# A change to a kernel

A Trainium2 kernel in raw Bass. Each change is traced through the code before it is run; then its result is given, and at the end why.

## The inputs

From the reference program:

~~~python
kernel_name = 'mk_seq_preln_d1_jaxref_r8_3cba2c'
~~~

The reference program's inputs, by name, type and shape:

~~~text
L0_attn_x: float32 [8, 1024, 128]
L0_attn_W_in: float32 [512, 128]
L0_attn_conv_w: float32 [256, 1, 4]
L0_attn_conv_b: float32 [256]
L0_attn_W_x: float32 [32, 256]
L0_attn_W_dt: float32 [16, 256]
L0_attn_b_dt: float32 [16]
L0_attn_A_log: float32 [16]
L0_attn_D: float32 [256]
L0_attn_W_out: float32 [128, 256]
L0_ffn_sW1: float32 [1, 128, 512]
L0_ffn_sb1: float32 [1, 512]
L0_ffn_sW2: float32 [1, 512, 128]
L0_ffn_sb2: float32 [1, 128]
L0_ffn_rW1: float32 [15, 128, 256]
L0_ffn_rb1: float32 [15, 256]
L0_ffn_rW2: float32 [15, 256, 128]
L0_ffn_rb2: float32 [15, 128]
L0_ffn_gW: float32 [128, 15]
L0_ffn_gb: float32 [15]
~~~

## The kernel

This version passes the check below. Parts that the changes do not touch are left out, as marked.

~~~python
from contextlib import ExitStack
import concourse.bass as bass
from concourse import mybir
FP32 = mybir.dt.float32
BF16 = mybir.dt.bfloat16
U32 = mybir.dt.uint32
I32 = mybir.dt.int32
ALU = mybir.AluOpType
ACT = mybir.ActivationFunctionType
AX = mybir.AxisListType
P = 128
NB = 8
L = 1024
C = L // P
N = 16
E = 256
EH = E // P
LV = 7
CG = 4
G = C // CG
HALF = P // 2
EPS = 1e-5
K_PARTS = [0, 0, 1, 1, 0, 2]
Q_PARTS = [0, 1, 0, 1, 2, 0]
NCMB = len(K_PARTS)
KR = NCMB * N
NX = 15
NE = 16
TOPK = 3
F = 256
FH = F // P
NWE = F + FH + P + FH * P
FS = 512
TOK = NB * L
REG = TOK + P
XW_ = P + 1
UN = 8
NT = -(-(TOK * TOPK // P + NX) // UN) * UN
SPARE = NT - TOK * TOPK // P
SKIP = 30000.0
QD = 4
QB = 512
NQ = TOK // QB
NQE = 6
class Tile:
    def __init__(self, i, c, un):
        self.i, self.c, self.un = i, c, un
    def at(self, per, k):
        return self.i * (self.un * per) + (self.c * per + k)
    def uses(self, bufs, per):
        return self.i * (self.un // bufs * per) + (self.c // bufs + 1) * per
    def next(self, d=1):
        return Tile(self.i, self.c + d, self.un)
    def prior(self, bufs, per):
        return self.i * (self.un // bufs * per) + self.c // bufs * per
    def index(self):
        return self.i * self.un + self.c
    def pair(self):
        return self.i * (self.un // 2) + self.c // 2, self.c % 2
def j_at(j):
    at = j.index()
    return slice(at, at + 1) if isinstance(at, int) else bass.ds(at, 1)
def every(eng, prologue, step, count, un):
    prologue()
    for c in range(un):
        step(Tile(0, c, un), 0)
    with eng.Fori(0, (count - 2 * un) // un) as i:
        for c in range(un, 2 * un):
            step(Tile(i, c, un), 0)
    for c in range(count - un, count):
        step(Tile(0, c, un), count - c)
class Batch:
    def __init__(self, i, c):
        self.i, self.c = i, c
    def at(self, per, k):
        return self.i * (2 * per) + (self.c * per + k)
    def uses(self, per):
        return self.i * per + (self.c // 2 + 1) * per
    @property
    def par(self):
        return self.c % 2
    def next(self, d=1):
        return Batch(self.i, self.c + d)
    def index(self):
        return self.i * 2 + self.c
def wait(eng, sem, value):
    if isinstance(value, int) and value <= 0:
        return
    eng.wait_ge(sem, value)
def wait_all(eng, *waits):
    ready = [(s, v if isinstance(v, int) else eng.snap(v)) for s, v in waits]
    for s, v in ready:
        wait(eng, s, v)
def build(nc, d, out):
    ctx, first, second = ExitStack(), ExitStack(), ExitStack()
    with ctx:
        stack = [ctx]
        def sb(name, shape, dt=FP32):
            return stack[0].enter_context(nc.sbuf_tensor(name, shape, dt))
        def pb(name, shape, dt=FP32):
            return ctx.enter_context(nc.psum_tensor(name, shape, dt))
        def sem(name):
            return ctx.enter_context(nc.semaphore(name))
        ident = sb("ident", [P, P]); GK = sb("GK", [P, NB, TOPK, C])
        TROW = sb("TROW", [1, NT], I32); TEXP = sb("TEXP", [1, NT], I32); TTAIL = sb("TTAIL", [1, NE], I32)
        gt = sb("gt", [1, 16]); zt = sb("zt", [P, XW_]); gtp = sb("gtp", [1, 10]); mh1 = sb("mh1", [1, 1])
        stack[0] = first
        XL = [sb(f"XL{k}", [P, C, P]) for k in range(2)]
        XN = sb("XN", [P, C, P]); XT = sb("XT", [P, L]); CA = sb("CA", [P, EH, L])
        U = [sb("U0", [P, EH, L])]; ZS = [sb("ZS0", [P, EH, L])]
        UT = [sb(f"UT{k}", [P, C, E]) for k in range(2)]
        QM = [sb(f"QM{k}", [P, C, P]) for k in range(2)]
        DG = [sb(f"DG{k}", [P, CG, P]) for k in range(G)]
        MT = [sb(f"MT{k}", [P, CG, P]) for k in range(G)]
        XQ = sb("XQ", [KR, C, LV * HALF], BF16); W = sb("W", [P, C * C * N])
# ... lines 116 to 123 left out
        XR = [sb(f"XR{k}", [P, C, P]) for k in range(2)]
        ST = sb("ST", [P, C, 6]); MV = sb("MV", [P, C, 2]); VE = sb("VE", [P, C]); RS = sb("RS", [P, C])
        U.append(sb("U1", [P, EH, L])); ZS.append(sb("ZS1", [P, EH, L]))
        D0 = sb("D0", [P, C, N]); AB = sb("AB", [P, C, N]); LN1 = sb("LN1", [P, C, N]); DEL = sb("DEL", [P, C, N])
        GG = sb("GG", [P, C, N]); DB = sb("DB", [P, C, N]); CT = sb("CT", [P, C, N]); TM = sb("TM", [P, C, N]); M0 = sb("M0", [P, C])
        KE = sb("KE", [P, 2, C, N]); EX = sb("EX", [P, LV + 1, P])
        X = sb("X", [P, LV, P]); R = sb("R", [P, LV, P]); PT = sb("PT", [P, 3, LV * P], BF16); PTQ = sb("PTQ", [P, 3, LV * HALF], BF16)
        QF = sb("QF", [P, P])
        XK = sb("XK", [KR, C, LV * P], BF16)
        HB = sb("HB", [P, E]); X1 = sb("X1", [P, C, P])
        XWB = [sb(f"XW{k}", [P, TOPK, C, XW_]) for k in range(2)]; ACC = sb("ACC", [P, C, P]); X2T = sb("X2T", [P, L]); IDR = sb("IDR", [P, TOPK, C])
        LG = sb("LG", [P, C, NE]); MX = sb("MX", [P, C, 8]); IX = sb("IX", [P, C, 8], U32); IXF = sb("IXF", [P, TOPK, C])
        DT = sb("DT", [P, C, NE + TOPK]); SE = sb("SE", [P, C]); RC = sb("RC", [P, C])
        OH = sb("OH", [P, TOPK, C, NE]); MKS = sb("MKS", [P, C, NE]); BT = sb("BT", [P, C + 1, NE]); PM_ = sb("PM_", [P, C, NE])
        PF = sb("PF", [P, TOPK, C]); PU = sb("PU", [P, TOPK, C], U32)
        CN = sb("CN", [1, 6, NE]); CI = sb("CI", [1, NE], I32)
        TF = R[0:1].rearrange("p l f -> p (l f)")[:, 0:4 * NT].rearrange("p (k n) -> p k n", k=4)
        stack[0] = second
        first.close()
        WE = sb("WE", [P, NX, NWE])
        SW1 = sb("SW1", [P, FS]); SB1 = sb("SB1", [P, FS // P]); SW2 = sb("SW2", [P, FS // P, P])
        XQB = [sb(f"XQB{k}", [P, QB]) for k in range(QD)]; HS = [sb(f"HS{k}", [P, FS // P, QB]) for k in range(2)]
        YSH = sb("YSH", [P, NQ, QB // P, P])
        XS = [sb(f"XS{k}", [P, XW_]) for k in range(UN)]; ID = [sb(f"ID{k}", [P, 1], U32) for k in range(UN)]
        WS = [sb(f"WS{k}", [P, NWE]) for k in range(UN)]; XTT = [sb(f"XTT{k}", [P, P]) for k in range(4)]
        HT = [sb(f"HT{k}", [P, FH, P]) for k in range(4)]; YT = [sb(f"YT{k}", [P, P]) for k in range(UN)]
        AQ = [sb(f"AQ{k}", [P, QB // P, P]) for k in range(QD)]
        YQ = [sb(f"YQ{k}", [P, TOPK, QB // P, P]) for k in range(QD)]
        OQ = [sb(f"OQ{k}", [P, QB // P, P]) for k in range(2)]
        second.close()
        stack[0] = ctx
        WD = [pb(f"WD{k}", [P, 1024]) for k in range(2)]
        SM = pb("SM", [P, 512]); PA = pb("PA", [P, CG, P]); PM = [pb(f"PM{k}", [P, 2, CG, HALF]) for k in range(2)]
        dk = nc.dram_tensor("dk", [3, C, N, LV * P], BF16)
        dq = nc.dram_tensor("dq", [3, C, N, LV * HALF], BF16)
        dx2t = nc.dram_tensor("dx2t", [P, NB, L], FP32)
        dacc = nc.dram_tensor("dacc", [NB, C, P, P], FP32)
        dslot = nc.dram_tensor("dslot", [NX * REG + SPARE * P, XW_], FP32)
        dy = nc.dram_tensor("dy", [TOPK * TOK, P], FP32)
        d_st, d_sc, d_z, d_tail = sem("d_stored"), sem("d_dispatched"), sem("d_spare"), sem("d_tails")
        p_x2t, p_lg, p_rk = sem("pe_x2t"), sem("pe_logits"), sem("pe_ranks")
        a_xc, a_x2t, a_ex, a_end = sem("act_xcopies"), sem("act_x2t"), sem("act_gates"), sem("act_end")
        v_ve2, v_xw, v_ids, v_lg, v_mk, v_pos, v_tab, v_zt = [sem("dve_" + x) for x in "var2 xw ids logits masks slots tables zt".split()]
# ... lines 167 to 174 left out
        p_s1, p_s2, a_s, v_q = sem("pe_shared_hidden"), sem("pe_shared"), sem("act_shared"), sem("dve_combined")
# ... lines 176 to 179 left out
        (p_xnt, p_xi, p_z, p_bcd, p_ut, p_dec, p_lv, p_hb, p_a, p_m, p_y, p_out) = [
            sem("pe_" + s) for s in "xnt xi z bcd ut dec lv hb a m y out".split()]
        (a_k, a_xt, a_c0, a_z, a_u, a_hb, a_ut, a_sp, a_ln, a_ke, a_e, a_h, a_m) = [
            sem("act_" + s) for s in "const xt c0 z u hb ut sp ln ke e hi mid".split()]
        (v_k, v_ln, v_ve, v_conv, v_ab, v_g, v_m0, v_w, v_x, v_r, v_l, v_m, v_gate, v_x1, v_c) = [
            sem("dve_" + s) for s in "const ln var conv ab g m0 w x rest lo merge gate x1 chain".split()]
        g_rs, g_dg, g_qm, g_gate, g_c = [sem("pool_" + s) for s in "rstd diag qm gate chain".split()]
        n_const = 0
        xv = d["x"].rearrange("b (t p) e -> b p t e", p=P)
        ov = out.rearrange("b (t p) e -> b p t e", p=P)
        def t_slot(j):
            o = j.c % 2 * 512
            return WD[0][:, o:o + P]
        def h_slot(j, h):
            k = j.c % 4
            bank = WD[1][:, k * 512:(k + 1) * 512] if k < 2 else SM[:] if k == 2 else PA[:].rearrange("p c t -> p (c t)")
            return bank[:, h * P:(h + 1) * P]
        def s_slot(f):
            return WD[1][:, f * 512:(f + 1) * 512] if f < 2 else PM[f - 2][:].rearrange("p a c t -> p (a c t)")
        def o_slot(j):
            return PM[j.c % 2][:].rearrange("p a c t -> p (a c t)")[:, 0:P]
        block = ctx.enter_context(nc.Block())
        def steps(eng, prologue, step):
            prologue(Batch(0, 0))
            for b in (0, 1):
                step(Batch(0, b))
            with eng.Fori(0, (NB - 4) // 2) as i:
                step(Batch(i, 2))
                step(Batch(i, 3))
            for b in (NB - 2, NB - 1, NB):
                step(Batch(0, b))
        def has(b):
            if not isinstance(b.i, int):
                return True, True, True
            return b.c < NB - 1, b.c < NB, b.c > 0
        SLOT = {"xnt": 0, "out": 1, "xi0": 0, "xi1": 1, "z0": 0, "z1": 1, "ua": 0, "ub": 1, "x2t": 0, "y0": 1, "lg": 0, "lv": 1,
                "rk": 0, "y1": 1}
        consts = [(ident, "ident"), (onesm, "onesm"), (tlv, "tlv"), (tend, "tend"), (msk, "msk"), (rowmask, "rowmask"),
                  (w_in, "w_in"), (conv_w, "conv_w"), (conv_b, "conv_b"), (w_bcd, "w_bcd"), (bdt, "bdt"), (alog, "alog"),
                  (dcol, "dcol"), (w_out, "w_out"), (gw, "gw"), (gb, "gb"), (sb2, "sb2"), (iota, "iota"), (idc, "idc"),
                  (ereg, "ereg"), (tri, "tri"), (tilei, "tilei")]
        NCONST = 16 * len(consts)
        @block.sync
        def _(sp):
            sp.dma_start(XL[0][:], xv[0]).then_inc(d_x[0], 16)
            for tile, name in consts:
                sp.dma_start(tile[:], d[name]).then_inc(d_c, 16)
            sp.dma_start(XL[1][:], xv[1]).then_inc(d_x[1], 16)
            def parts(n):
                fresh, merged, landed = n.at(1, 1), n.at(4, 0), n.at(32, 32)
                if not isinstance(n.i, int):
                    fresh, merged, landed = sp.snap(fresh), sp.snap(merged), sp.snap(landed)
                wait(sp, p_m, merged)
                sp.wait_ge(v_l, fresh)
                sp.dma_start(dk.ap().rearrange("q c n f -> (c n) q f"), PT[:]).then_inc(d_w, 16)
                sp.dma_start(dq.ap().rearrange("q c n f -> (c n) q f"), PTQ[:]).then_inc(d_w, 16)
                sp.wait_ge(d_w, landed)
                for k in range(NCMB):
                    sp.dma_start(XK[k * N:(k + 1) * N], dk[K_PARTS[k]].rearrange("c n f -> n c f")).then_inc(d_r, 16)
                    sp.dma_start(XQ[k * N:(k + 1) * N], dq[Q_PARTS[k]].rearrange("c n f -> n c f")).then_inc(d_r, 16)
            def number(b):
                return b.index() if isinstance(b.i, int) else sp.snap(b.index())
            def load(b):
                at = number(b.next(2))
                sp.wait_ge(v_ln, b.at(1, 1))
                sp.dma_start(XL[b.par][:], xv[at]).then_inc(d_x[b.par], 16)
            def residual(b):
                at = number(b)
                wait(sp, v_x1, b.at(1, -1))
                sp.dma_start(XR[b.par][:], xv[at]).then_inc(d_xr[b.par], 16)
            def store(m):
                at = number(m)
                sp.wait_ge(a_x2t, m.at(1, 1))
                sp.dma_start(dx2t[:, at, :], X2T[:]).then_inc(d_st, 16)
            def store_acc(b):
                at = number(b)
                sp.wait_ge(g_acc, b.at(1, 1))
                sp.dma_start(dacc[at].rearrange("c p e -> p c e"), ACC[:]).then_inc(d_ac, 16)
            def expert_weights():
                sp.wait_ge(v_ln, NB)
                sp.wait_ge(p_xnt, NB)
                sp.wait_ge(p_z, 2 * NB)
                sp.wait_ge(a_u, 2 * NB)
                sp.wait_ge(v_gated, 2 * (NB - 1))
                sp.wait_ge(p_out, NB - 1)
                sp.dma_start(WE[:], d["we"]).then_inc(d_e, 16)
            def shared_in(q):
                b, c = q.pair()
                wait(sp, p_s1, q.at(FS // P, FS // P * (1 - QD)))
                sp.dma_start(XQB[q.c % QD][:], dx2t[:, b, c * QB:(c + 1) * QB]).then_inc(d_q[q.c % QD], 16)
            def shared_start():
                sp.wait_ge(p_y, 2 * NB)
                for tile, name in ((SW1, "sw1"), (SB1, "sb1"), (SW2, "sw2")):
                    sp.dma_start(tile[:], d[name]).then_inc(d_sw, 16)
                sp.wait_ge(d_st, 16 * -(-NQE // 2))
                for c in range(QD):
                    shared_in(Tile(0, c, QD))
# ... lines 277 to 291 left out
            def prologue(b):
                sp.wait_ge(v_zt, 1)
                for k in range(SPARE):
                    sp.dma_start(dslot[NX * REG + k * P:NX * REG + (k + 1) * P], zt[:]).then_inc(d_z, 16)
                parts(b)
                load(b)
# ... lines 298 to 312 left out
            def rows(j):
                at = sp.value_load(TROW[0:1, j_at(j)], min_val=0, max_val=NX * REG + SPARE * P - P)
                wait(sp, a_id, j.at(1, 1 - UN))
                sp.dma_start(XS[j.c % UN][:], dslot[bass.ds(at, P)]).then_inc(d_xs[j.c % UN], 16)
            every(sp, lambda: None, lambda j, left: rows(j), NT, UN)
            def sums_in(q):
                b, c = q.pair()
                wait(sp, g_sum, q.at(1, 1 - QD))
                sp.dma_start(AQ[q.c % QD][:], dacc[b, c * 4:c * 4 + 4].rearrange("c p e -> p c e")).then_inc(d_aq[q.c % QD], 16)
            def results_in(q):
                b, c = q.pair()
                k = q.c % QD
                ts = slice(c * 4, c * 4 + 4)
                wait(sp, v_q, q.at(1, 1 - QD))
                for r in range(TOPK):
                    src = dy.ap().rearrange("(k b c p) e -> k b p c e", k=TOPK, b=NB, p=P)[r, b, :, ts]
                    sp.dma_start(YQ[k][:, r], src).then_inc(d_qy[k], 16)
            def block_out(q):
                b, c = q.pair()
                sp.wait_ge(v_q, q.at(1, 1))
                sp.dma_start(ov[b, :, c * 4:c * 4 + 4], OQ[q.c % 2][:]).then_inc(d_o2[q.c % 2], 16)
# ... lines 334 to 352 left out
        def _(g):
# ... lines 354 to 356 left out
            def rstd(n):
                g.wait_ge(v_ve, n.at(1, 1))
                g.tensor_tensor(RS[:], VE[:], mhalf[:], ALU.pow).then_inc(g_rs, 1)
            def rstd2(b):
                g.wait_ge(v_ve2, b.at(1, 1))
                g.tensor_tensor(RS[:], VE[:], mhalf[:], ALU.pow).then_inc(g_rs2, 1)
            def diag(n):
                g.wait_ge(v_m0, n.at(1, 1))
                wait(g, v_m, n.at(2, 0))
                for k in range(G):
                    g.tensor_tensor(DG[k][:], ident[:].unsqueeze(1).broadcast_to([P, CG, P]),
                                    M0[:, k * CG:(k + 1) * CG].unsqueeze(2).broadcast_to([P, CG, P]), ALU.mult).then_inc(g_dg, 1)
            def qmask(n):
                g.wait_ge(v_x, n.at(1, 1))
                wait(g, p_y, n.at(2, -2))
                g.tensor_tensor(QM[n.par][:], QF[:].unsqueeze(1).broadcast_to([P, C, P]),
                                rowmask[:].unsqueeze(2).broadcast_to([P, C, P]), ALU.mult).then_inc(g_qm, 1)
            def acc(b):
                XW = XWB[b.par]
                g.wait_ge(v_xw, b.at(1, 1))
                wait(g, d_ac, b.at(16, 0))
                g.tensor_tensor(ACC[:], X1[:], XW[:, 0, :, 0:P], ALU.add).then_inc(g_c2, 1)
                g.wait_ge(g_c2, b.at(1, 1))
                g.tensor_tensor(ACC[:], ACC[:], sb2[:].unsqueeze(1).broadcast_to([P, C, P]), ALU.add).then_inc(g_acc, 1)
            def dispatch(m, choices):
                XW = XWB[m.par]
                if choices[0] == 0:
                    g.wait_ge(v_pos, m.at(1, 1))
                    g.wait_ge(a_xc, m.at(2, 2))
                    g.wait_ge(v_ids, m.at(1, 1))
                    g.tensor_tensor(gtp[:, m.par:m.par + 1], mh1[:], mh1[:], ALU.add)
                for k in choices:
                    for t in range(C):
                        g.indirect_dma_start(dslot.ap(), bass.IndirectOffsetOnAxis(ap=PU[:, k, t:t + 1], axis=0), XW[:, k, t, :], None).then_inc(d_sc, 16)
            def prologue(b):
                rstd(b)
                g.wait_ge(d_c, NCONST)
                rstd(b.next()); diag(b); qmask(b)
# ... lines 395 to 415 left out
            def result(j, left):
                g.wait_ge(v_y, j.at(1, 1))
                g.wait_ge(a_id, j.at(1, 1))
                wait(g, g_s, j.at(1, 0))
                g.tensor_tensor(gtp[:, 2:3], mh1[:], mh1[:], ALU.add).then_inc(g_s, 1)
                g.indirect_dma_start(dy.ap(), bass.IndirectOffsetOnAxis(ap=ID[j.c % UN][:, 0:1], axis=0), YT[j.c % UN][:], None,
                                     bounds_check=TOPK * TOK - 1, oob_is_err=False).then_inc(d_ys[j.c % UN], 16)
            every(g, lambda: None, result, NT, UN)
            def add_up(q, left):
                g.wait_ge(a_ysh, q.at(1, 1))
                g.wait_ge(d_aq[q.c % QD], q.uses(QD, 16))
                g.tensor_tensor(YSH[:, q.index()], YSH[:, q.index()], AQ[q.c % QD][:], ALU.add).then_inc(g_sum, 1)
# ... lines 428 to 431 left out
        def _(a):
            a.wait_ge(d_c, NCONST)
            a.activation(aneg[:], alog[:], ACT.Exp).then_inc(a_k, 1)
            def wide(sl):
                return WD[sl]
            def front(n, s0):
                a.wait_ge(p_xnt, n.at(1, 1))
                wait(a, p_z, n.at(2, 0))
                a.activation(XT[:], WD[s0][:], ACT.Copy).then_inc(a_xt, 1)
                for h in range(EH):
                    a.wait_ge(p_xi, n.at(2, h + 1))
                    wait(a, a_u, n.at(2, 0))
                    a.activation(CA[:, h], WD[SLOT[f"xi{h}"]][:], ACT.Identity, scale=conv_w[:, h, 3:4], bias=conv_b[:, h:h + 1]).then_inc(a_c0, 1)
            def hb(b):
                a.wait_ge(p_hb, b.at(1, 1))
                wait(a, p_y, b.at(2, 0))
                a.activation(HB[:], SM[:, 0:E], ACT.Copy).then_inc(a_hb, 1)
            def silus(n, s0):
                for h in range(EH):
                    a.wait_ge(v_conv, n.at(2, h + 1))
                    wait(a, p_out, n.at(1, -1))
                    a.activation(U[n.par][:, h], CA[:, h], ACT.Silu).then_inc(a_u, 1)
                for h in range(EH):
                    a.wait_ge(p_z, n.at(2, h + 1))
                    wait(a, v_gated, n.at(2, -2))
                    a.activation(ZS[n.par][:, h], WD[SLOT[f"z{h}"]][:], ACT.Silu).then_inc(a_z, 1)
            def ut(n, s5):
                for h in range(2):
                    a.wait_ge(p_ut, n.at(2, h + 1))
                    wait(a, p_y, n.at(2, -2))
                    a.activation(UT[n.par][:, 4 * h:4 * h + 4, :], WD[(s5 + h) % 2][:].rearrange("p (t e) -> p t e", e=E), ACT.Copy).then_inc(a_ut, 1)
            def soft(n):
                a.wait_ge(v_ab, n.at(1, 1))
                a.activation(AB[:], AB[:], ACT.Exp, scale=-1.0).then_inc(a_sp, 1)
                a.wait_ge(a_sp, n.at(1, 1))
                wait(a, v_g, n.at(1, 0))
                a.activation(LN1[:], AB[:], ACT.Ln, bias=1.0).then_inc(a_ln, 1)
            def expo(n, s8):
                a.wait_ge(p_dec, n.at(1, 1))
                wait(a, v_w, n.at(1, 0))
                a.activation(KE[:], SM[:, 0:2 * C * N].rearrange("p (a c n) -> p a c n", a=2, n=N), ACT.Exp).then_inc(a_ke, 1)
                a.wait_ge(p_lv, n.at(1, 1))
                wait(a, v_x, n.at(1, 0))
                a.activation(EX[:], WD[s8][:].rearrange("p (l t) -> p l t", t=P), ACT.Exp).then_inc(a_e, 1)
            def split(n):
                a.wait_ge(v_x, n.at(1, 1))
                wait(a, d_w, n.at(32, 0))
                a.activation(PT[:, 0], X[:].rearrange("p l t -> p (l t)"), ACT.Copy).then_inc(a_h, 1)
                a.wait_ge(v_r, n.at(1, 1))
                a.activation(PT[:, 1], R[:].rearrange("p l t -> p (l t)"), ACT.Copy).then_inc(a_m, 1)
            def copies(b):
                XW = XWB[b.par]
                a.wait_ge(v_xw, b.at(1, 1))
                for k in (1, 2):
                    a.activation(XW[:, k, :, 0:P], XW[:, 0, :, 0:P], ACT.Copy).then_inc(a_xc, 1)
            def x2t(m):
                a.wait_ge(p_x2t, m.at(1, 1))
                wait(a, p_lg, m.at(1, 0))
                wait(a, d_st, m.at(16, 0))
                a.activation(X2T[:], WD[SLOT["x2t"]][:], ACT.Copy).then_inc(a_x2t, 1)
            def gates(m):
                a.wait_ge(v_lg, m.at(1, 1))
                a.activation(DT[:], DT[:], ACT.Exp).then_inc(a_ex, 1)
            def prologue(b):
                front(b, 0); silus(b, 0); ut(b, SLOT["ua"]); soft(b); expo(b, SLOT["lv"]); split(b)
# ... lines 497 to 520 left out
            def shared(q):
                for f in range(FS // P):
                    a.wait_ge(p_s1, q.at(4, f + 1))
                    if f == 0:
                        wait(a, p_s2, q.at(1, -1))
                    a.activation(HS[q.c % 2][:, f], s_slot(f), ACT.Gelu, bias=SB1[:, f:f + 1]).then_inc(a_s, 1)
            def kept(q, left):
                if left != 1:
                    shared(q.next())
                a.wait_ge(p_s2, q.at(1, 1))
                a.activation(YSH[:, q.c], PA[:], ACT.Copy).then_inc(a_ysh, 1)
# ... lines 532 to 535 left out
            def turned(j):
                a.wait_ge(p_t, j.at(1, 1))
                wait(a, p_1, j.at(1, -3))
                a.activation(XTT[j.c % 4][:], t_slot(j), ACT.Copy).then_inc(a_tt, 1)
            def hidden(j, left):
                a.wait_ge(p_1, j.at(1, 1))
                wait(a, p_2, j.at(1, -3))
                for h in range(FH):
                    x = a.activation(HT[j.c % 4][:, h], h_slot(j, h), ACT.Gelu, bias=WS[j.c % UN][:, F + h:F + h + 1])
                x.then_inc(a_g, 1)
                a.wait_ge(d_xs[j.c % UN], j.uses(UN, 16))
                wait(a, d_ys[j.c % UN], j.prior(UN, 16))
                a.activation(ID[j.c % UN][:], XS[j.c % UN][:, P:], ACT.Copy).then_inc(a_id, 1)
                if not left or left > 3:
                    turned(j.next(3))
            def first_tiles():
                for c in range(3):
                    turned(Tile(0, c, UN))
# ... lines 554 to 558 left out
        def _(v):
            chain = {"done": 0, "loop": None, "base": 0, "k": 0}
            gates_ = [0]
            def link(ins, b=None):
                ins.then_inc(v_c, 1)
                chain["k"] += 1
                v.wait_ge(v_c, chain["done"] + chain["k"] if chain["loop"] is None else chain["loop"].at(NCH, chain["base"] + chain["k"]))
            def step_over():
                v.memset(gt[:, gates_[0] % 16:gates_[0] % 16 + 1], 0.0)
                gates_[0] += 1
            def ln(n):
                v.wait_ge(d_x[n.par], n.uses(16))
                for t in range(C):
                    x = v.bn_stats(ST[:, t], XL[n.par][:, t])
                link(x)
                step_over()
                for t in range(C):
                    x = v.bn_aggr(MV[:, t], ST[:, t])
                link(x)
                wait(v, g_rs, n.at(1, 0))
                v.tensor_scalar(VE[:], MV[:, :, 1], EPS, None, ALU.add).then_inc(v_ve, 1)
            def ln_apply(n):
                v.wait_ge(g_rs, n.at(1, 1))
                wait(v, p_xnt, n.at(1, 0))
                for t in range(C):
                    x = v.tensor_scalar(XN[:, t], XL[n.par][:, t], MV[:, t, 0:1], RS[:, t:t + 1], ALU.subtract, ALU.mult)
                x.then_inc(v_ln, 1)
            def conv(n, h):
                if True:
                    ps = WD[SLOT[f"xi{h}"]]
                    v.wait_ge(a_c0, n.at(2, h + 1))
                    for k in (2, 1, 0):
                        j = 3 - k
                        x = v.scalar_tensor_tensor(CA[:, h, j:], ps[:, 0:L - j], conv_w[:, h, k:k + 1], CA[:, h, j:], ALU.mult, ALU.add)
                        if k:
                            link(x)
                    x.then_inc(v_conv, 1)
            def merge(b, k):
# ... lines 597 to 600 left out
                for l in (3, 2, 1, 0):
# ... lines 602 to 610 left out
                    if l:
                        link(x)
                x.then_inc(v_m, 1)
            def tok_a(n):
                sm = SM[:, 0:C * 3 * N].rearrange("p (c k n) -> p c k n", k=3, n=N)
                v.wait_ge(p_bcd, n.at(1, 1))
                link(v.tensor_tensor(D0[:], sm[:, :, 0], bdt[:].unsqueeze(1).broadcast_to([P, C, N]), ALU.add))
                wait(v, a_ln, n.at(1, 0))
                v.scalar_tensor_tensor(AB[:], D0[:], -1.0, D0[:], ALU.mult, ALU.max).then_inc(v_ab, 1)
            def tok_b(n):
                sm = SM[:, 0:C * 3 * N].rearrange("p (c k n) -> p c k n", k=3, n=N)
                v.wait_ge(a_ln, n.at(1, 1))
                link(v.scalar_tensor_tensor(DEL[:], D0[:], 0.0, LN1[:], ALU.max, ALU.add))
                wait(v, p_lv, n.at(1, 0))
                v.tensor_tensor(GG[:], DEL[:], aneg2[:].unsqueeze(1).broadcast_to([P, C, N]), ALU.mult)
                v.tensor_tensor(DB[:], DEL[:], sm[:, :, 1], ALU.mult)
                v.tensor_copy(CT[:], sm[:, :, 2]).then_inc(v_g, 1)
                v.wait_ge(v_g, n.at(1, 1))
                link(v.tensor_tensor(TM[:], DB[:], CT[:], ALU.mult))
                wait(v, g_dg, n.at(2, 0))
                v.tensor_reduce(M0[:], TM[:], AX.X, ALU.add).then_inc(v_m0, 1)
            def gate(b, k, s):
                v.wait_ge(p_y, b.at(2, k + 1))
                sl = slice(k * 512, k * 512 + 512)
                GT = U[b.par]
                for h in range(EH):
                    x = v.scalar_tensor_tensor(GT[:, h, sl], U[b.par][:, h, sl], dcol[:, h:h + 1], WD[s][:, h * 512:(h + 1) * 512], ALU.mult, ALU.add)
                x.then_inc(v_gate, 1)
            def gate_z(b, k):
                sl = slice(k * 512, k * 512 + 512)
                GT = U[b.par]
                v.wait_ge(v_gate, b.at(2, k + 1))
                v.tensor_tensor(GT[:, :, sl], GT[:, :, sl], ZS[b.par][:, :, sl], ALU.mult).then_inc(v_gated, 1)
            def facs(n):
# ... lines 645 to 653 left out
                x.then_inc(v_w, 1)
                v.wait_ge(a_e, n.at(1, 1))
                wait(v, a_h, n.at(1, 0))
                dbt, ct = SM[:, 2 * P:3 * P], SM[:, 3 * P:4 * P]
# ... lines 658 to 664 left out
            def split_middle(n):
                v.wait_ge(a_h, n.at(1, 1))
                v.tensor_tensor(R[:].rearrange("p l t -> p (l t)"), X[:].rearrange("p l t -> p (l t)"), PT[:, 0], ALU.subtract).then_inc(v_r, 1)
            def split_low(n):
                v.wait_ge(a_m, n.at(1, 1))
                link(v.tensor_tensor(PT[:, 2], R[:].rearrange("p l t -> p (l t)"), PT[:, 1], ALU.subtract))
                for l in range(LV):
                    src = PT[:, :, l * P:(l + 1) * P].rearrange("p q (k a j) -> p q k a j", a=2, j=1 << l)[:, :, :, 1]
                    x = v.tensor_copy(PTQ[:, :, l * HALF:(l + 1) * HALF].rearrange("p q (k j) -> p q k j", j=1 << l), src)
                x.then_inc(v_l, 1)
            def x1(b, s):
                v.wait_ge(p_out, b.at(1, 1))
                v.wait_ge(d_xr[b.par], b.uses(16))
                wait(v, g_acc, b.at(1, 0))
                v.tensor_tensor(X1[:], WD[s][:].rearrange("p (t e) -> p t e", e=P), XR[b.par][:], ALU.add).then_inc(v_x1, 1)
            def ln2(b):
                v.wait_ge(v_x1, b.at(1, 1))
                step_over()
                for t in range(C):
                    x = v.bn_stats(ST[:, t], X1[:, t])
                link(x)
                step_over()
                for t in range(C):
                    x = v.bn_aggr(MV[:, t], ST[:, t])
                link(x)
                v.tensor_scalar(VE[:], MV[:, :, 1], EPS, None, ALU.add).then_inc(v_ve2, 1)
            def ln2_apply(b):
                XW = XWB[b.par]
                v.wait_ge(g_rs2, b.at(1, 1))
                wait(v, d_sc, b.at(16 * TOPK * C, -16 * TOPK * C))
                for t in range(C):
                    x = v.tensor_scalar(XW[:, 0, t, 0:P], X1[:, t], MV[:, t, 0:1], RS[:, t:t + 1], ALU.subtract, ALU.mult)
                x.then_inc(v_xw, 1)
                v.tensor_copy(XW[:, :, :, P], IDR[:]).then_inc(v_ids, 1)
                v.wait_ge(v_ids, b.at(1, 1))
                link(v.tensor_scalar(IDR[:], IDR[:], float(L), None, ALU.add))
            def top(m):
                v.wait_ge(p_lg, m.at(1, 1))
                wait(v, v_pos, m.at(1, 0))
                link(v.tensor_tensor(LG[:], WD[SLOT["lg"]][:, 0:C * NE].rearrange("p (c e) -> p c e", e=NE),
                                     gb[:].unsqueeze(1).broadcast_to([P, C, NE]), ALU.add))
                step_over()
                for t in range(C):
# ... lines 708 to 713 left out
                mx0 = MX[:, :, 0:1]
                v.tensor_tensor(DT[:, :, 0:NE], LG[:], mx0.broadcast_to([P, C, NE]), ALU.subtract)
                v.tensor_tensor(DT[:, :, NE:], MX[:, :, 0:TOPK], mx0.broadcast_to([P, C, TOPK]), ALU.subtract).then_inc(v_lg, 1)
                link(v.tensor_copy(IXF[:], IX[:, :, 0:TOPK].rearrange("p c k -> p k c")))
                link(v.tensor_tensor(OH[:].rearrange("p k c e -> p (k c) e"), iota[:].unsqueeze(1).broadcast_to([P, TOPK * C, NE]),
                                     IXF[:].rearrange("p k c -> p (k c)").unsqueeze(2).broadcast_to([P, TOPK * C, NE]), ALU.is_equal))
                link(v.tensor_tensor(MKS[:], OH[:, 0], OH[:, 1], ALU.add))
                v.tensor_tensor(MKS[:], MKS[:], OH[:, 2], ALU.add).then_inc(v_mk, 1)
                v.wait_ge(a_ex, m.at(1, 1))
                link(v.tensor_reduce(SE[:], DT[:, :, 0:NE], AX.X, ALU.add))
                link(v.reciprocal(RC[:], SE[:]))
                v.tensor_tensor(GK[:, m.index()], DT[:, :, NE:].rearrange("p c k -> p k c"),
                                RC[:].unsqueeze(1).broadcast_to([P, TOPK, C]), ALU.mult)
            def slots(m):
                v.wait_ge(p_rk, m.at(1, 1))
                rk = WD[SLOT["rk"]][:, 0:2 * C * NE].rearrange("p (a c e) -> p a c e", a=2, e=NE)
                for t in range(C):
                    link(v.tensor_tensor(BT[:, t + 1], BT[:, t], rk[:, 1, t], ALU.add))
                link(v.tensor_tensor(PM_[:], rk[:, 0], BT[:, 0:C], ALU.add))
                link(v.tensor_tensor(OH[:], OH[:], PM_[:].unsqueeze(1).broadcast_to([P, TOPK, C, NE]), ALU.mult))
                link(v.tensor_reduce(PF[:], OH[:], AX.X, ALU.add))
                wait(v, d_sc, m.at(16 * TOPK * C, 0))
                v.tensor_copy(BT[:, 0], BT[:, C])
                v.tensor_copy(PU[:], PF[:]).then_inc(v_pos, 1)
            v.memset(zt[:], 0.0).then_inc(v_k, 1)
            v.wait_ge(v_k, 1)
            v.memset(zt[:, P:], SKIP).then_inc(v_zt, 1)
            v.memset(W[:], 0.0).then_inc(v_k, 1)
            v.memset(PA[:], 0.0).then_inc(v_k, 1)
            def constants():
                v.wait_ge(a_k, 1)
                v.wait_ge(d_c, NCONST)
                v.tensor_scalar(aneg2[:], aneg[:], -1.0, None, ALU.mult).then_inc(v_k, 1)
                v.tensor_copy(IDR[:], idc[:]).then_inc(v_k, 1)
                v.tensor_copy(BT[:, 0], ereg[:]).then_inc(v_k, 1)
                v.wait_ge(v_k, 6)
            def prologue(z):
                ln(z); constants(); ln_apply(z); conv(z, 0); conv(z, 1); ln(z.next()); tok_a(z); ln_apply(z.next()); tok_b(z); facs(z); split_middle(z); split_low(z)
            NL = {"front": 4 + 1 + 2 + 6 + 1, "back": 8 + 3, "route": 8 + C + 3, "ln": 2}
            def step(b):
                front, back, route = has(b)
                n, m = b.next(), b.next(-1)
                normal = front and not (isinstance(b.i, int) and b.c >= NB - 2)
                if not isinstance(b.i, int):
                    if chain["loop"] is None:
                        chain["base"] = chain["done"] + chain["k"] - NCH * b.c
                    chain["loop"], chain["k"], chain["done"] = b, 0, 0
                elif chain["loop"] is not None:
                    chain["done"], chain["loop"], chain["k"] = chain["base"] + NCH * b.c, None, 0
                if route:
                    x1(m, SLOT["out"])
                    ln2(m)
                if front:
                    conv(n, 0)
                if route:
                    ln2_apply(m)
                if front:
                    conv(n, 1)
                if back:
                    merge(b, 0)
                if front:
                    tok_a(n)
                if normal:
                    ln(n.next())
                if back:
                    gate(b, 0, SLOT["y0"])
                    gate_z(b, 0)
                    merge(b, 1)
                if front:
                    tok_b(n)
                if normal:
                    ln_apply(n.next())
                if route:
                    top(m)
                if front:
                    facs(n)
                if back:
                    gate(b, 1, SLOT["y1"])
                if front:
                    split_middle(n)
                if back:
                    gate_z(b, 1)
                if front:
                    split_low(n)
                if route:
                    slots(m)
                if not isinstance(b.i, int):
                    assert chain["k"] == NCH, chain["k"]
            NCH = sum(NL.values())
            steps(v, prologue, step)
            v.wait_ge(v_pos, NB)
            cnt, tiles, starts = CN[:, 0], CN[:, 1], CN[:, 2]
            link(v.tensor_tensor(cnt, BT[0:1, 0], ereg[0:1], ALU.subtract))
            link(v.tensor_scalar(cnt, cnt, float(P - 1), None, ALU.add))
            link(v.tensor_copy(CI[:], cnt))
            link(v.tensor_scalar(CI[:], CI[:], 7, None, ALU.arith_shift_right))
            link(v.tensor_copy(tiles, CI[:]))
# ... lines 811 to 813 left out
            CMP = XK[0:1].rearrange("p c f -> p (c f)").bitcast(FP32)[:, 0:NT * NX].rearrange("p (t e) -> p t e", e=NX)
# ... lines 815 to 835 left out
            def take(j):
                e = v.value_load(TEXP[0:1, j_at(j)], min_val=0, max_val=NX - 1)
                wait(v, p_2, j.at(1, 1 - UN))
                v.tensor_copy(WS[j.c % UN][:], WE[:, e]).then_inc(v_ws, 1)
            def give(j):
                v.wait_ge(p_2, j.at(1, 1))
                wait(v, d_ys[j.c % UN], j.prior(UN, 16))
                v.tensor_tensor(YT[j.c % UN][:], o_slot(j), WS[j.c % UN][:, F + FH:F + FH + P], ALU.add).then_inc(v_y, 1)
            def tile(j, left):
                if not left or left > 3:
                    take(j.next(3))
                give(j)
            def first_two():
                for c in range(3):
                    take(Tile(0, c, UN))
            every(v, first_two, tile, NT, UN)
            def combine(q, left):
                b, c = q.pair()
                k = q.c % QD
                T = QB // P
                YO = OQ[q.c % 2]
# ... lines 857 to 859 left out
                for r in range(TOPK):
                    for t in range(T):
                        so_far = YSH[:, q.index(), t] if r == 0 else YO[:, t]
                        x = v.scalar_tensor_tensor(YO[:, t], YQ[k][:, r, t], GK[:, b, r, c * T + t:c * T + t + 1], so_far, ALU.mult, ALU.add)
                    if r < TOPK - 1:
                        x.then_inc(v_cq, 1)
                        v.wait_ge(v_cq, q.at(TOPK - 1, r + 1))
                x.then_inc(v_q, 1)
            every(v, lambda: None, combine, NQ, QD)
        @block.tensor
        def _(t):
            t.wait_ge(d_c, NCONST)
            t.wait_ge(v_k, 3)
            release = {"xnt": (a_xt, 1, 1), "xi0": (v_conv, 2, 1), "xi1": (v_conv, 2, 2), "z0": (a_z, 2, 1), "z1": (a_z, 2, 2),
                       "x2t": (a_x2t, 1, 1), "lg": (v_lg, 1, 1), "rk": (v_pos, 1, 1), "ua": (a_ut, 2, 1), "ub": (a_ut, 2, 2), "lv": (a_e, 1, 1), "y0": (v_gate, 2, 1), "y1": (v_gate, 2, 2), "out": (v_x1, 1, 1)}
            last_use = {}
            def slot(name, b):
                k = SLOT[name]
                if k in last_use:
                    prev, of = last_use[k]
                    sem_, per, which = release[prev]
                    t.wait_ge(sem_, of.at(per, which))
                last_use[k] = (name, b)
                return WD[k]
            def p1(n):
                ps = slot("xnt", n)
                t.wait_ge(v_ln, n.at(1, 1))
                for c in range(C):
                    x = t.transpose(ps[:, c * P:(c + 1) * P], XN[:, c], ident[:])
                x.then_inc(p_xnt, 1)
                t.wait_ge(a_xt, n.at(1, 1))
            def inner(n, which):
                for m in which:
                    ps = slot(("xi0", "xi1", "z0", "z1")[m], n)
                    for k in range(2):
                        x = t.matmul(ps[:, k * 512:(k + 1) * 512], w_in[:, m * P:(m + 1) * P], XT[:, k * 512:(k + 1) * 512], start=True, stop=True)
                    x.then_inc(p_xi if m < 2 else p_z, 1)
            def p2(n, b):
                t.wait_ge(a_u, n.at(2, 2))
# ... lines 899 to 904 left out
                for k in range(2):
                    ps = slot(("ua", "ub")[k], n)
                    for c in range(4):
                        for h in range(EH):
                            o = (c * EH + h) * P
                            x = t.transpose(ps[:, o:o + P], U[n.par][:, h, (4 * k + c) * P:(4 * k + c + 1) * P], ident[:])
                    x.then_inc(p_ut, 1)
            def p3(n):
                t.wait_ge(v_g, n.at(1, 1))
                g2 = GG[:].rearrange("p c n -> p (c n)")
                ps = slot("lv", n)
                for k in range(2):
                    x = t.matmul(ps[:, k * 512:(k + 1) * 512], g2, tlv[:, k * 512:(k + 1) * 512], start=True, stop=True)
                x.then_inc(p_lv, 1)
                t.matmul(SM[:, 0:P], tend[:], g2, start=True, stop=True)
                t.matmul(SM[:, P:2 * P], onesm[:], g2, start=True, stop=True)
                t.transpose(SM[:, 2 * P:3 * P], DB[:].rearrange("p c n -> p (c n)"), ident[:])
                t.transpose(SM[:, 3 * P:4 * P], CT[:].rearrange("p c n -> p (c n)"), ident[:]).then_inc(p_dec, 1)
            def states(b):
                t.wait_ge(v_w, b.at(1, 1))
                t.wait_ge(v_x, b.at(1, 1))
                t.wait_ge(a_ut, b.at(2, 2))
                for c in range(C - 1):
                    x = t.matmul(SM[:, 0:E], W[:, c * P:(c + 1) * P], UT[b.par][:, c], start=(c == 0), stop=(c == C - 2))
                x.then_inc(p_hb, 1)
            def levels(b, k):
                if k == 0:
                    t.wait_ge(d_r, b.at(32 * NCMB, 32 * NCMB))
                wait(t, v_m, b.at(2, k))
                def pair(out_, c, l, s0, sn, t0, tn):
                    return t.matmul(out_, XK[:, c, l * P + s0:l * P + s0 + sn], XQ[:, c, l * HALF + t0:l * HALF + t0 + tn], start=True, stop=True)
                for cc in range(CG):
                    c = k * CG + cc
                    for l in (6, 5, 4):
                        w = 1 << l
                        for blk in range(P // (2 * w)):
                            s = blk * 2 * w
                            x = pair(PA[s:s + w, cc, s + w:s + 2 * w], c, l, s, w, blk * w, w)
                x.then_inc(p_a, 1)
                for q in range(2):
                    for l in (3 - 2 * q, 2 - 2 * q):
                        for cc in range(CG):
                            x = pair(PM[q][:, (3 - l) % 2, cc], k * CG + cc, l, 0, P, 0, HALF)
                    x.then_inc(p_m, 1)
            def ys(b, k):
                ps = slot(f"y{k}", b)
                t.wait_ge(v_m, b.at(2, k + 1))
                t.wait_ge(a_hb, b.at(1, 1))
                t.wait_ge(g_qm, b.at(1, 1))
                for cc in range(CG):
                    c = k * CG + cc
                    for h in range(EH):
                        o = ps[:, h * 512 + cc * P:h * 512 + (cc + 1) * P]
                        t.matmul(o, UT[b.par][:, c, h * P:(h + 1) * P], MT[k][:, cc], start=True, stop=False)
                        x = t.matmul(o, HB[:, h * P:(h + 1) * P], QM[b.par][:, c], start=False, stop=True)
                x.then_inc(p_y, 1)
            def x2t(m):
                XW = XWB[m.par]
                t.wait_ge(v_xw, m.at(1, 1))
                ps = slot("x2t", m)
                for c in range(C):
                    x = t.transpose(ps[:, c * P:(c + 1) * P], XW[:, 0, c, 0:P], ident[:])
                x.then_inc(p_x2t, 1)
            def logits(m):
                t.wait_ge(a_x2t, m.at(1, 1))
                ps = slot("lg", m)
                for c in range(C):
                    x = t.matmul(ps[:, c * NE:(c + 1) * NE], X2T[:, c * P:(c + 1) * P], gw[:], start=True, stop=True)
                x.then_inc(p_lg, 1)
            def ranks(m):
                t.wait_ge(v_mk, m.at(1, 1))
                ps = slot("rk", m)
                mk = MKS[:].rearrange("p c e -> p (c e)")
                t.matmul(ps[:, 0:P], tri[:], mk, start=True, stop=True)
                t.matmul(ps[:, P:2 * P], onesm[:], mk, start=True, stop=True).then_inc(p_rk, 1)
            def outp(b):
                GT = U[b.par]
                ps = slot("out", b)
                t.wait_ge(v_gated, b.at(2, 2))
                for c in range(C):
                    for h in range(EH):
                        x = t.matmul(ps[:, c * P:(c + 1) * P], GT[:, h, c * P:(c + 1) * P], w_out[:, h], start=(h == 0), stop=(h == EH - 1))
                x.then_inc(p_out, 1)
            def step(b):
                front, back, route = has(b)
                n, m = b.next(), b.next(-1)
                if not isinstance(b.i, int) or b.c == NB - 2:
                    last_use.update({0: ("rk", m.next(-1)), 1: ("y1", m)})
                if route:
                    outp(m)
                if back:
                    states(b)
                if front:
                    p1(n)
                    inner(n, (0, 1))
                if back:
                    levels(b, 0)
                if front:
                    inner(n, (2, 3))
                    p2(n, b)
                if route:
                    x2t(m)
                if back:
                    ys(b, 0)
                if route:
                    logits(m)
                if back:
                    levels(b, 1)
                if front:
                    p3(n)
                if route:
                    ranks(m)
                if back:
                    ys(b, 1)
            def prologue(b):
                p1(b); inner(b, (0, 1, 2, 3)); p2(b, None); p3(b)
            steps(t, prologue, step)
            def s_up(q):
                t.wait_ge(d_q[q.c % QD], q.uses(QD, 16))
                for f in range(FS // P):
                    wait(t, a_s, q.at(4, f + 1 - 4))
                    t.matmul(s_slot(f), SW1[:, f * P:(f + 1) * P], XQB[q.c % QD][:], start=True, stop=True).then_inc(p_s1, 1)
            def s_down(q):
                t.wait_ge(a_s, q.at(4, 4))
                wait(t, a_ysh, q.at(1, 0))
                for c in range(QB // P):
                    for f in range(FS // P):
                        x = t.matmul(PA[:, c], HS[q.c % 2][:, f, c * P:(c + 1) * P], SW2[:, f], start=(f == 0), stop=(f == FS // P - 1))
                x.then_inc(p_s2, 1)
            def block(q, left):
                if left != 1:
                    s_up(q.next())
                s_down(q)
# ... lines 1038 to 1046 left out
            def turn(j):
                t.wait_ge(d_xs[j.c % UN], j.uses(UN, 16))
                wait(t, a_tt, j.at(1, -1))
                t.transpose(t_slot(j), XS[j.c % UN][:, 0:P], ident[:]).then_inc(p_t, 1)
            def up(j):
                t.wait_ge(a_tt, j.at(1, 1))
                t.wait_ge(v_ws, j.at(1, 1))
                wait(t, a_g, j.at(1, -3))
                for h in range(FH):
                    x = t.matmul(h_slot(j, h), WS[j.c % UN][:, h * P:(h + 1) * P], XTT[j.c % 4][:], start=True, stop=True)
                x.then_inc(p_1, 1)
            def down(j):
                t.wait_ge(a_g, j.at(1, 1))
                wait(t, v_y, j.at(1, -1))
                for h in range(FH):
                    x = t.matmul(o_slot(j), HT[j.c % 4][:, h], WS[j.c % UN][:, F + FH + P + h * P:F + FH + P + (h + 1) * P], start=(h == 0), stop=(h == FH - 1))
                x.then_inc(p_2, 1)
            def tile(j, left):
                if not left or left > 3:
                    turn(j.next(3))
                if not left or left > 2:
                    up(j.next(2))
                down(j)
            def first_two():
                for c in range(3):
                    turn(Tile(0, c, UN))
                for c in range(2):
                    up(Tile(0, c, UN))
            t.wait_ge(v_pos, NB)
            every(t, first_two, tile, NT, UN)
            t.wait_ge(v_y, NT)
# ... lines 1078 to 1080 left out
def kernel(**inputs):
# ... lines 1082 to 1085 left out
    def two(a):
        return np.ascontiguousarray(a.reshape(2, 128, -1).transpose(1, 0, 2))
# ... lines 1088 to 1122 left out
    for k, a in arr.items():
        a = np.ascontiguousarray(a)
        arrays[f"in_{k}_dram"] = a
        d[k] = nc.dram_tensor(f"in_{k}_dram", a.shape, _mybir.dt.from_np(a.dtype), kind="ExternalInput").ap()
    out = nc.dram_tensor("out_0_dram", (8, 1024, 128), _mybir.dt.float32, kind="ExternalOutput").ap()
# ... lines 1128 to 1131 left out
~~~

## The check

Each version is built for the chip and then run in the instruction-level simulator with its race detector on. The run must end, and the outputs must be finite and agree with the reference within bounds. A version can fail by a data race, a semaphore race, a deadlock, NaN or inf, wrong values, a read of memory that it has not written, or a refusal by the build. The simulator fills memory that was never written with NaN and refuses most reads of bytes that still belong to an earlier tile.

## Change 1, to the kernel above

~~~diff
--- before.py
+++ after.py
@@ -195,7 +195,7 @@
             bank = WD[1][:, k * 512:(k + 1) * 512] if k < 2 else SM[:] if k == 2 else PA[:].rearrange("p c t -> p (c t)")
             return bank[:, h * P:(h + 1) * P]
         def s_slot(f):
-            return WD[1][:, f * 512:(f + 1) * 512] if f < 2 else PM[f - 2][:].rearrange("p a c t -> p (a c t)")
+            return (WD[1][:, 0:512], WD[1][:, 512:], WD[0][:, 512:], PM[1][:].rearrange("p a c t -> p (a c t)"))[f]
         def o_slot(j):
             return PM[j.c % 2][:].rearrange("p a c t -> p (a c t)")[:, 0:P]
         block = ctx.enter_context(nc.Block())
@@ -213,7 +213,7 @@
                 return True, True, True
             return b.c < NB - 1, b.c < NB, b.c > 0
         SLOT = {"xnt": 0, "out": 1, "xi0": 0, "xi1": 1, "z0": 0, "z1": 1, "ua": 0, "ub": 1, "x2t": 0, "y0": 1, "lg": 0, "lv": 1,
-                "rk": 0, "y1": 1}
+                "y1": 1}
         consts = [(ident, "ident"), (onesm, "onesm"), (tlv, "tlv"), (tend, "tend"), (msk, "msk"), (rowmask, "rowmask"),
                   (w_in, "w_in"), (conv_w, "conv_w"), (conv_b, "conv_b"), (w_bcd, "w_bcd"), (bdt, "bdt"), (alog, "alog"),
                   (dcol, "dcol"), (w_out, "w_out"), (gw, "gw"), (gb, "gb"), (sb2, "sb2"), (iota, "iota"), (idc, "idc"),
@@ -726,7 +726,7 @@
                                 RC[:].unsqueeze(1).broadcast_to([P, TOPK, C]), ALU.mult)
             def slots(m):
                 v.wait_ge(p_rk, m.at(1, 1))
-                rk = WD[SLOT["rk"]][:, 0:2 * C * NE].rearrange("p (a c e) -> p a c e", a=2, e=NE)
+                rk = PM[0][:].rearrange("p a c t -> p (a c t)")[:, 0:2 * C * NE].rearrange("p (a c e) -> p a c e", a=2, e=NE)
                 for t in range(C):
                     link(v.tensor_tensor(BT[:, t + 1], BT[:, t], rk[:, 1, t], ALU.add))
                 link(v.tensor_tensor(PM_[:], rk[:, 0], BT[:, 0:C], ALU.add))
@@ -765,6 +765,8 @@
                     ln2(m)
                 if front:
                     conv(n, 0)
+                if route and (not isinstance(b.i, int) or b.c > 1):
+                    slots(m.next(-1))
                 if route:
                     ln2_apply(m)
                 if front:
@@ -795,7 +797,7 @@
                     gate_z(b, 1)
                 if front:
                     split_low(n)
-                if route:
+                if isinstance(b.i, int) and b.c == NB:
                     slots(m)
                 if not isinstance(b.i, int):
                     assert chain["k"] == NCH, chain["k"]
@@ -871,7 +873,7 @@
             t.wait_ge(d_c, NCONST)
             t.wait_ge(v_k, 3)
             release = {"xnt": (a_xt, 1, 1), "xi0": (v_conv, 2, 1), "xi1": (v_conv, 2, 2), "z0": (a_z, 2, 1), "z1": (a_z, 2, 2),
-                       "x2t": (a_x2t, 1, 1), "lg": (v_lg, 1, 1), "rk": (v_pos, 1, 1), "ua": (a_ut, 2, 1), "ub": (a_ut, 2, 2), "lv": (a_e, 1, 1), "y0": (v_gate, 2, 1), "y1": (v_gate, 2, 2), "out": (v_x1, 1, 1)}
+                       "x2t": (a_x2t, 1, 1), "lg": (v_lg, 1, 1), "ua": (a_ut, 2, 1), "ub": (a_ut, 2, 2), "lv": (a_e, 1, 1), "y0": (v_gate, 2, 1), "y1": (v_gate, 2, 2), "out": (v_x1, 1, 1)}
             last_use = {}
             def slot(name, b):
                 k = SLOT[name]
@@ -930,6 +932,7 @@
             def levels(b, k):
                 if k == 0:
                     t.wait_ge(d_r, b.at(32 * NCMB, 32 * NCMB))
+                    wait(t, v_pos, b.at(1, -1))
                 wait(t, v_m, b.at(2, k))
                 def pair(out_, c, l, s0, sn, t0, tn):
                     return t.matmul(out_, XK[:, c, l * P + s0:l * P + s0 + sn], XQ[:, c, l * HALF + t0:l * HALF + t0 + tn], start=True, stop=True)
@@ -973,7 +976,9 @@
                 x.then_inc(p_lg, 1)
             def ranks(m):
                 t.wait_ge(v_mk, m.at(1, 1))
-                ps = slot("rk", m)
+                if not (isinstance(m.i, int) and m.c == NB - 1):
+                    t.wait_ge(v_m, m.at(2, 4))
+                ps = PM[0][:].rearrange("p a c t -> p (a c t)")
                 mk = MKS[:].rearrange("p c e -> p (c e)")
                 t.matmul(ps[:, 0:P], tri[:], mk, start=True, stop=True)
                 t.matmul(ps[:, P:2 * P], onesm[:], mk, start=True, stop=True).then_inc(p_rk, 1)
@@ -989,15 +994,15 @@
                 front, back, route = has(b)
                 n, m = b.next(), b.next(-1)
                 if not isinstance(b.i, int) or b.c == NB - 2:
-                    last_use.update({0: ("rk", m.next(-1)), 1: ("y1", m)})
+                    last_use.update({0: ("lg", m.next(-1)), 1: ("y1", m)})
+                if front:
+                    p1(n)
                 if route:
                     outp(m)
+                if front:
+                    inner(n, (0, 1))
                 if back:
                     states(b)
-                if front:
-                    p1(n)
-                    inner(n, (0, 1))
-                if back:
                     levels(b, 0)
                 if front:
                     inner(n, (2, 3))
~~~

### Trace

1. Hunks in order.
 - `s_slot`: f=2 moves from PM[0] to `WD[0][:, 512:]`; f=0, 1 and 3 keep their banks.
 - `SLOT`: "rk" goes.
 - `slots`: rk is read from PM[0], columns 0:256.
 - DVE `step`: `slots(m.next(-1))` after `conv(n, 0)`, and `slots(m)` only at b.c == NB.
 - `release`: "rk" goes.
 - `levels(b, 0)`: new wait on v_pos at b-1.
 - `ranks`: new wait on v_m, output in PM[0], no `slot` call.
 - PE `step`: the seed for slot 0 becomes "lg"; `p1(n)` moves before `outp(m)`, and `states(b)` after `inner(n, (0, 1))`.

2. Shared slots. Before the first shared block, WD[0] columns 512:1024 last held `x2t(7)`, which ACT reads in `X2T[:], WD[SLOT["x2t"]][:]`. `logits(7)` opens with `t.wait_ge(a_x2t, m.at(1, 1))`, so PE has seen that read end before `steps` returns; `s_up` is defined after that. lg(7) is in the other bank, columns 0:128. PM[1] was last read by merge(7,1), and `ys(7, 1)` waited for v_m at 16. Later blocks wait on a_s per f, and that count does not depend on the bank. The lines that call the early shared blocks are left out.

3. Does `t_slot` for odd j (WD[0], 512:640) meet a Gelu read of f=2? The last `s_down` waits `a_s, q.at(4, 4)`, so all four reads are done before a following turn. In the other direction, `t.wait_ge(v_y, NT)` before the remaining blocks implies every XTT copy ended. The operands are one bank each, 512 fp32, legal for a matmul.

4. Schedule of `slots`. b=0 and b=1 run none. Loop b=2 (i=0, c=2) has m=(0,1), so slots(0); b=3 gives 1; i=1 gives 2 and 3. b=6 and b=7 give 4 and 5. b=8 gives 6, then 7 at the end. Each batch occurs once, in order.

5. Chain counts: a loop step still has one `slots`, C+3 links, so `assert chain["k"] == NCH` holds. At b=2 the base is actual increments minus 2*NCH, which absorbs the missing slots of b=1. Four loop steps bring the count to base + 6*NCH, exactly what `chain["done"]` takes at b.c=6. At b=8 Python counts both calls.

6. Data of `slots(m-1)` one step later. OH and MKS were made by top(m-1); the next writer is top(m), later on DVE in the same step, and it waits `v_pos, m.at(1, 0)`. `ranks(m-1)` has read MKS by p_rk, which `slots` awaits. PU keeps its wait on d_sc. ST, MV, VE and X1, used by `ln2(m)` beforehand, are not names in `slots`. These hold.

7. PM[0] before the rank write. In step b PE issues `levels(b, 1)`, which fills PM[0], then `ranks(b-1)`. Wait value: m.at(2, 4) = 2(b-1)+4 = 2b+2, the count after merge(b,1). b=1: 4. b=2, m=(0,1): 6. b=7: 16. At b=8 m.c is 7 and the wait is skipped, but `ys(7, 1)` has already waited for 16. rk(6) in PM[0] is read by slots(6), earlier on DVE than top(7), whose v_mk `ranks(7)` awaits.

8. PM[0] after the rank write. The next writer is `levels(b, 0)` of the following step, with v_pos at b-1: b=2 asks 1, slots(0) done; b=7 asks 6, slots(5) done; b=1 asks 0 and is skipped, with no earlier ranks. The reads of rk end with links before the PU copy that raises v_pos. Since the Trainium skill's PSUM page has a collision count per bank and quadrant, the whole bank matters, and both waits cover it. `start=True` on two column ranges clears bits only, and no group stays open there. `o_slot` uses PM[0] after PE waits v_pos for NB.

9. Slot 0 without rk. At the start of step b, the last user is lg of m-1 (logits in step b-1). The seed `("lg", m.next(-1))` gives v_lg at m, the count after top(m-1); v_lg rises after LG was read with a link. At b=7 Python carries lg(5) from step 6. The seed for slot 1, y1 of m, still meets outp first.

10. Can the waits form a cycle between PE and DVE? levels(b,0) needs slots(b-2), which needs conv(n,0), which needs a_c0, which needs inner(n,(0,1)), issued earlier on PE. inner's xi1 needs v_x1(m), from DVE x1(m), which needs p_out, issued before inner. ranks needs merge(b,1), which is ahead of top(m) on DVE; PE needed top(m) already through v_mk. No cycle here.

11. Does p1 before outp close one? p1 needs v_ln(n), raised in DVE step b-1, and a_xt(n). U of parity n is rewritten by silus after `p_out, n.at(1, -1)`, that is after outp(m); outp still precedes inner(n). `states` reads W and UT and writes SM; inner touches neither SM nor those, so its waits carry over.

12. ACT order is what a_xt depends on. Were `hb(b)` ahead of `front(n)` on ACT, hb would wait for p_hb from states, now behind p1's wait on a_xt, and both queues would stop. The ACT step lines are left out. The printed order of definitions (front, hb, silus) is consistent with front first, but does not settle it.

13. Pool. `dispatch(m)` now gets v_pos in the next DVE step. Before that, DVE needs `g_acc` of m for x1 and nothing printed that must follow dispatch(m); `rstd2` feeds ln2_apply, which is behind slots. Pool's step lines are left out too. slots(m-1) waits d_sc at 384*(m-1), dispatches through m-2, whose v_pos rose one step earlier.

14. Weighing. Every changed bank has a guarding count that comes out right at the first, middle and last trips, and the chain arithmetic holds. The riskiest new access is the rank matmul into PM[0], closed by `t.wait_ge(v_m, m.at(2, 4))` on one side and `wait(t, v_pos, b.at(1, -1))` on the other. The remaining risk is a deadlock through the unseen ACT or Pool order. The forecast is a pass.

Verdict before the run: it passes the check (chance of passing: 77 in 100).

### Result

The version passed the check.

## Why change 1 passed

A near version failed with a data race:

~~~text
PsumBankConflict: PSUM bank conflict (core 0): PE WRITE(PM0) and the earlier DVE READ(PM0) both use PSUM bank 6, partitions 0-31, and nothing orders them: the earlier instruction is DVE instruction #1323 and engine PE is only synchronized with DVE instructions through #1319.
Prior Instruction I-4571 : DVE TensorTensor wait:S[pe_ranks]>=8 out=[dt.float32@BT_set+16:[[144, 128], [1, 16]]] in=[dt.float32@BT_set:[[144, 128], [1, 16]], dt.float32@PM0_set+128:[[512, 128], [1, 16]]] op=AluOpType.add  update:S[dve_chain]++1
[cut]
~~~

From that version to this one:

~~~diff
--- before.py
+++ after.py
@@ -196,5 +196,5 @@
             return bank[:, h * P:(h + 1) * P]
         def s_slot(f):
-            return WD[1][:, f * 512:(f + 1) * 512] if f < 2 else PM[f - 2][:].rearrange("p a c t -> p (a c t)")
+            return (WD[1][:, 0:512], WD[1][:, 512:], WD[0][:, 512:], PM[1][:].rearrange("p a c t -> p (a c t)"))[f]
         def o_slot(j):
             return PM[j.c % 2][:].rearrange("p a c t -> p (a c t)")[:, 0:P]
~~~

The weakest point is the last rank result. `slots` now reads rk from PM[0], and for batch 7 it runs at `if isinstance(b.i, int) and b.c == NB:`. No `levels` call follows, so the `v_pos` wait added there protects only earlier batches.

With the old `s_slot`, f=2 is PM[0]. For the first shared block, `s_up` waits on `d_q`, and its `a_s` wait is skipped (3 - 4 = -1). The printed loads behind `d_q` wait for `p_y` and `d_st`, not `v_pos`.

The near version shows the result: a PE write to PM0 against a DVE add that waits `S[pe_ranks]>=8` and reads `PM0_set+128`. That is the first BT add of `slots(7)`, which reads `rk[:, 1, 0]`. The printed part of the message does not name the PE instruction, but the f=2 bank is all that the passing version moves, so the write is the f=2 matmul in `s_up`.

The passing version differs only in `s_slot`: f=2 goes to `WD[0][:, 512:]`, whose last reader, `x2t(7)` on ACT, is awaited in `logits(7)`. The next printed PM[0] writer is `o_slot`, behind `t.wait_ge(v_pos, NB)`. Before the change rk sat in WD[0], apart from the shared slots.

The rule is the message's and the PSUM page's: PE and DVE must be ordered on one bank and quadrant.

On a chip. No chip run of this version is shown, and a pass in the simulator leaves that open.

The trace in hindsight. The forecast was right. Steps 7 and 8 carry most of the case: the `v_m` counts 2b+2 and the `v_pos` counts b-1 recount correctly. The end of step 8, `o_slot` behind `v_pos` at NB, and step 2 supply the two facts that decide batch 7.

The trace never joins them. It checks the new f=2 bank but does not say that the old one would meet the rk read of `slots(7)`, and step 14 names two waits that do not order that read against a shared block.

Steps 12 and 13 rested on left-out ACT and Pool lines, and step 2 on left-out calls of the early blocks. The pass settles the deadlock doubts in the simulator.

To carry over. When a PSUM result moves to another bank and its reader moves later, list every later user of that bank, including the next phase's, and find for the last batch a wait on the reader's semaphore before the first such write.
